# Reordering of the token-embedding tail: coarse-level matmuls, their evacuation, and the fusion matmul's accumulation order across TensorE, ScalarE, VectorE and the weight-load queue

A Trainium2 kernel in raw Bass, reviewed for correctness before it was run.

## The reference

~~~python
import numpy as np
import jax
import jax.numpy as jnp
def _softmax(x, axis=-1):
    return jax.nn.softmax(x, axis=axis)
def _gelu(x):
    return jax.nn.gelu(x, approximate=True)
def _silu(x):
    return jax.nn.silu(x)
def _sigmoid(x):
    return jax.nn.sigmoid(x)
def _layernorm(x, axis=-1, eps=1e-05):
    m = jnp.mean(x, axis=axis, keepdims=True)
    v = jnp.var(x, axis=axis, keepdims=True)
    return (x - m) / jnp.sqrt(v + eps)
def _scatter_add(tgt, idx, src, axis=0):
    return tgt.at[idx].add(src)
def _segment_sum(src, seg, n):
    return jax.ops.segment_sum(src, seg, n)
kernel_name = 'mk_vit_tower_d1_tok_img768_r4_696f25'
def setup_inputs(seed: int=0):
    np.random.seed(seed)
    _w = jnp.asarray
    def _rec_inputs():
        import jax
        import jax.numpy as jnp
        _rk = jax.random.key(seed)
        x = -0.000596345 + 1.00056 * jax.random.normal(jax.random.fold_in(_rk, 1), (2, 3, 64, 64), jnp.float32)
        return x
    x = _rec_inputs()
    def _L0_tok_setup():
        import jax, jax.numpy as jnp
        import numpy as np
        B = 16
        IMG = 64
        CH = 3
        EMBED = 64
        GP = 16
        PRE = [1, 2, 4]
        N_LEVELS = 3
        FUSED = EMBED * N_LEVELS
        def hilbert_flat_indices(n):
            t = np.arange(n * n, dtype=np.int64)
            x = np.zeros(n * n, dtype=np.int64)
            y = np.zeros(n * n, dtype=np.int64)
            s = 1
            while s < n:
                rx = 1 & t // 2
                ry = 1 & (t ^ rx)
                swap = ry == 0
                flip = swap & (rx == 1)
                x = np.where(flip, s - 1 - x, x)
                y = np.where(flip, s - 1 - y, y)
                x2 = np.where(swap, y, x)
                y2 = np.where(swap, x, y)
                x, y = (x2, y2)
                x = x + s * rx
                y = y + s * ry
                t = t // 4
                s *= 2
            return y * n + x
        def _level(x, idx, W, b, p, gp):
            Bsz, C, H, _ = x.shape
            h = H // p
            t = x.reshape(Bsz, C, h, p, h, p).transpose(0, 2, 4, 3, 5, 1).reshape(Bsz, h * h, p * p * C)
            t = t[:, idx]
            t = t.reshape(Bsz, h * h // gp, gp * p * p * C)
            return t @ W.T + b
        def _interp_linear(x, n_out):
            L = x.shape[1]
            pos = (jnp.arange(n_out, dtype=jnp.float32) + 0.5) * (L / n_out) - 0.5
            pos = jnp.clip(pos, 0.0, L - 1)
            i0 = jnp.floor(pos).astype(jnp.int32)
            i1 = jnp.minimum(i0 + 1, L - 1)
            w = (pos - i0).astype(x.dtype)
            return x[:, i0] * (1.0 - w)[None, :, None] + x[:, i1] * w[None, :, None]
        key = jax.random.key(seed)
        ks = jax.random.split(key, 9)
        inp = {'x': jax.random.normal(ks[0], (B, CH, IMG, IMG), jnp.float32)}
        for i, p in enumerate(PRE):
            din = CH * p * p * GP
            inp[f'W{i}'] = jax.random.normal(ks[1 + 2 * i], (EMBED, din), jnp.float32) * din ** (-0.5)
            inp[f'b{i}'] = jax.random.normal(ks[2 + 2 * i], (EMBED,), jnp.float32) * 0.02
        inp['Wf'] = jax.random.normal(ks[7], (FUSED, FUSED), jnp.float32) * FUSED ** (-0.5)
        inp['bf'] = jax.random.normal(ks[8], (FUSED,), jnp.float32) * 0.02
        for i, p in enumerate(PRE):
            inp[f'idx{i}'] = jnp.asarray(hilbert_flat_indices(IMG // p), jnp.int32)
        return inp
    _L0_tok_all = _L0_tok_setup()
    _L0_tok_in = {k: v for k, v in _L0_tok_all.items() if k in ('W0', 'b0', 'W1', 'b1', 'W2', 'b2', 'Wf', 'bf', 'idx0', 'idx1', 'idx2')}
    del _L0_tok_all
    def _L0_attn_setup():
        import jax, jax.numpy as jnp
        import numpy as np
        key = jax.random.key(seed)
        ks = jax.random.split(key, 4)
        B, S, D = (8, 512, 192)
        lim = (6.0 / (D + D)) ** 0.5
        Z = jax.random.normal(ks[0], (B, S, D), dtype=jnp.float32)
        Wq = jax.random.uniform(ks[1], (D, D), dtype=jnp.float32, minval=-lim, maxval=lim)
        Wk = jax.random.uniform(ks[2], (D, D), dtype=jnp.float32, minval=-lim, maxval=lim)
        Wv = jax.random.uniform(ks[3], (D, D), dtype=jnp.float32, minval=-lim, maxval=lim)
        bq = jnp.zeros((D,), dtype=jnp.float32)
        bk = jnp.zeros((D,), dtype=jnp.float32)
        bv = jnp.zeros((D,), dtype=jnp.float32)
        return {'Z': Z, 'Wq': Wq, 'bq': bq, 'Wk': Wk, 'bk': bk, 'Wv': Wv, 'bv': bv}
    _L0_attn_all = _L0_attn_setup()
    _L0_attn_in = {k: v for k, v in _L0_attn_all.items() if k in ('Wq', 'bq', 'Wk', 'bk', 'Wv', 'bv')}
    del _L0_attn_all
    def _L0_ffn_setup():
        import jax, jax.numpy as jnp
        import numpy as np
        E, C, F, K = (8, 192, 768, 2)
        key = jax.random.key(seed)
        k0, k1, k2, k3 = jax.random.split(key, 4)
        B, T = (8, 512)
        return {'x': jax.random.normal(k0, (B, T, C), jnp.float32), 'router_w': jax.random.normal(k1, (E, C), jnp.float32) * 0.02, 'w1': jax.random.normal(k2, (E, C, F), jnp.float32) * 0.02, 'b1': jnp.zeros((E, F), jnp.float32), 'w2': jax.random.normal(k3, (E, F, C), jnp.float32) * 0.02, 'b2': jnp.zeros((E, C), jnp.float32)}
    _L0_ffn_all = _L0_ffn_setup()
    _L0_ffn_in = {k: v for k, v in _L0_ffn_all.items() if k in ('router_w', 'w1', 'b1', 'w2', 'b2')}
    del _L0_ffn_all
    return {'x': x, 'L0_tok_W0': _L0_tok_in['W0'], 'L0_tok_b0': _L0_tok_in['b0'], 'L0_tok_W1': _L0_tok_in['W1'], 'L0_tok_b1': _L0_tok_in['b1'], 'L0_tok_W2': _L0_tok_in['W2'], 'L0_tok_b2': _L0_tok_in['b2'], 'L0_tok_Wf': _L0_tok_in['Wf'], 'L0_tok_bf': _L0_tok_in['bf'], 'L0_tok_idx0': _L0_tok_in['idx0'], 'L0_tok_idx1': _L0_tok_in['idx1'], 'L0_tok_idx2': _L0_tok_in['idx2'], 'L0_attn_Wq': _L0_attn_in['Wq'], 'L0_attn_bq': _L0_attn_in['bq'], 'L0_attn_Wk': _L0_attn_in['Wk'], 'L0_attn_bk': _L0_attn_in['bk'], 'L0_attn_Wv': _L0_attn_in['Wv'], 'L0_attn_bv': _L0_attn_in['bv'], 'L0_ffn_router_w': _L0_ffn_in['router_w'], 'L0_ffn_w1': _L0_ffn_in['w1'], 'L0_ffn_b1': _L0_ffn_in['b1'], 'L0_ffn_w2': _L0_ffn_in['w2'], 'L0_ffn_b2': _L0_ffn_in['b2']}
def reference(x, L0_tok_W0, L0_tok_b0, L0_tok_W1, L0_tok_b1, L0_tok_W2, L0_tok_b2, L0_tok_Wf, L0_tok_bf, L0_tok_idx0, L0_tok_idx1, L0_tok_idx2, L0_attn_Wq, L0_attn_bq, L0_attn_Wk, L0_attn_bk, L0_attn_Wv, L0_attn_bv, L0_ffn_router_w, L0_ffn_w1, L0_ffn_b1, L0_ffn_w2, L0_ffn_b2):
    import jax
    import jax.numpy as jnp
    def _L0_tok_ref(x, W0, b0, W1, b1, W2, b2, Wf, bf, idx0, idx1, idx2):
        import jax, jax.numpy as jnp
        import numpy as np
        B = 16
        IMG = 64
        CH = 3
        EMBED = 64
        GP = 16
        PRE = [1, 2, 4]
        N_LEVELS = 3
        FUSED = EMBED * N_LEVELS
        def hilbert_flat_indices(n):
            t = np.arange(n * n, dtype=np.int64)
            x = np.zeros(n * n, dtype=np.int64)
            y = np.zeros(n * n, dtype=np.int64)
            s = 1
            while s < n:
                rx = 1 & t // 2
                ry = 1 & (t ^ rx)
                swap = ry == 0
                flip = swap & (rx == 1)
                x = np.where(flip, s - 1 - x, x)
                y = np.where(flip, s - 1 - y, y)
                x2 = np.where(swap, y, x)
                y2 = np.where(swap, x, y)
                x, y = (x2, y2)
                x = x + s * rx
                y = y + s * ry
                t = t // 4
                s *= 2
            return y * n + x
        def _level(x, idx, W, b, p, gp):
            Bsz, C, H, _ = x.shape
            h = H // p
            t = x.reshape(Bsz, C, h, p, h, p).transpose(0, 2, 4, 3, 5, 1).reshape(Bsz, h * h, p * p * C)
            t = t[:, idx]
            t = t.reshape(Bsz, h * h // gp, gp * p * p * C)
            return t @ W.T + b
        def _interp_linear(x, n_out):
            L = x.shape[1]
            pos = (jnp.arange(n_out, dtype=jnp.float32) + 0.5) * (L / n_out) - 0.5
            pos = jnp.clip(pos, 0.0, L - 1)
            i0 = jnp.floor(pos).astype(jnp.int32)
            i1 = jnp.minimum(i0 + 1, L - 1)
            w = (pos - i0).astype(x.dtype)
            return x[:, i0] * (1.0 - w)[None, :, None] + x[:, i1] * w[None, :, None]
        Ws = [(idx0, W0, b0, PRE[0]), (idx1, W1, b1, PRE[1]), (idx2, W2, b2, PRE[2])]
        outs = [_level(x, idx, W, b, p, GP) for idx, W, b, p in Ws]
        n_tokens = outs[0].shape[1]
        outs = [outs[0]] + [_interp_linear(o, n_tokens) for o in outs[1:]]
        y = jnp.concatenate(outs, axis=-1)
        return y @ Wf.T + bf
    def _L0_attn_ref(Z, Wq, bq, Wk, bk, Wv, bv):
        import jax, jax.numpy as jnp
        import numpy as np
        D = Z.shape[-1]
        scale = 1.0 / D ** 0.5
        Q = jnp.einsum('bsd,ed->bse', Z, Wq) + bq
        K = jnp.einsum('bsd,ed->bse', Z, Wk) + bk
        V = jnp.einsum('bsd,ed->bse', Z, Wv) + bv
        scores = jnp.einsum('bqd,bkd->bqk', Q, K) * scale
        attn = jax.nn.softmax(scores, axis=-1)
        Z_hat = jnp.einsum('bqk,bkd->bqd', attn, V)
        return Z_hat
    def _L0_ffn_ref(x, router_w, w1, b1, w2, b2):
        import jax, jax.numpy as jnp
        import numpy as np
        E, C, F, K = (8, 192, 768, 2)
        B, T, Cc = x.shape
        flat = x.reshape(-1, Cc)
        logits = flat @ router_w.T
        probs = jax.nn.softmax(logits.astype(jnp.float32), axis=-1)
        top_w, top_i = jax.lax.top_k(probs, K)
        top_w = (top_w / top_w.sum(-1, keepdims=True)).astype(x.dtype)
        out = jnp.zeros_like(flat)
        for e in range(E):
            w_e = jnp.sum(top_w * (top_i == e), axis=-1)[:, None]
            h = jax.nn.gelu(flat @ w1[e] + b1[e], approximate=False)
            out = out + w_e * (h @ w2[e] + b2[e])
        return out.reshape(B, T, Cc)
    h = _L0_tok_ref(x, L0_tok_W0, L0_tok_b0, L0_tok_W1, L0_tok_b1, L0_tok_W2, L0_tok_b2, L0_tok_Wf, L0_tok_bf, L0_tok_idx0, L0_tok_idx1, L0_tok_idx2)
    h = h + _L0_attn_ref(_layernorm(h, axis=-1), L0_attn_Wq, L0_attn_bq, L0_attn_Wk, L0_attn_bk, L0_attn_Wv, L0_attn_bv)
    h = h + _L0_ffn_ref(_layernorm(h, axis=-1), L0_ffn_router_w, L0_ffn_w1, L0_ffn_b1, L0_ffn_w2, L0_ffn_b2)
    return h
_drawn_inputs = setup_inputs
def setup_inputs(seed=0):
    import zlib
    import numpy as np
    out = dict(_drawn_inputs(seed))
    spreads = {'L0_attn_bq': (0.0, 0.364),
     'L0_attn_bk': (0.0, 0.8),
     'L0_attn_bv': (0.0, 0.1),
     'L0_ffn_b1': (0.0, 0.349),
     'L0_ffn_b2': (0.0, 0.1)}
    factors = {}
    for name, (base, spread) in spreads.items():
        noise = np.random.default_rng([zlib.crc32(name.encode()), seed]).standard_normal(out[name].shape)
        drawn = base * np.exp(spread * noise) if base else spread * noise
        out[name] = jnp.asarray(drawn.astype(out[name].dtype))
    for name, factor in factors.items():
        out[name] = (out[name] * factor).astype(out[name].dtype)
    return out
~~~

## The kernel before

This version passed the check below.

Parts that the change does not touch are left out, as marked.

~~~python
import numpy as np
import concourse.bass as bass
from concourse import mybir
from contextlib import ExitStack
BATCH, CHANNELS, IMAGE = 2, 3, 64
GROUP = 16
EMBED, LEVELS = 64, 3
MODEL = EMBED * LEVELS
EXPERTS, HIDDEN = 8, 768
SEQ = IMAGE * IMAGE // GROUP
TOKENS = BATCH * SEQ
PATCHES = [4096, 1024, 256]
LEVEL_TOKENS = [n // GROUP for n in PATCHES]
FEATURES = [3, 12, 48]
P = 128
LOW = 256
GATHER_ROWS = 48
B1 = 64
ROWS = B1 + GATHER_ROWS
PICKS = PATCHES[0]
PIECE = 512
PIECES = PICKS // PIECE
SPANS = [(0, 1), (1, 2), (2, 4), (4, 6), (6, 8)]
ROWS_IN = [0, PATCHES[1] // P, PATCHES[2] // P]
SPLIT = [0, GROUP // ROWS_IN[1], GROUP // ROWS_IN[2]]
GF = [0, ROWS_IN[1] * FEATURES[1], ROWS_IN[2] * FEATURES[2]]
TOKEN_TILES = TOKENS // P
C0, C1 = P, MODEL - P
XG = MODEL + C1
ROW = XG + EXPERTS
SLOT_TILES = 2 * TOKENS // P + EXPERTS - 1
TABLE = 2 * (SLOT_TILES // 2 + 1)
FK = HIDDEN // P
NH = HIDDEN // 2
W1 = HIDDEN + NH + FK
FIRST = 2 * TOKENS // P
YS = 4
EPS = 1e-5
K_LOW = 0
K_HIGH = K_LOW + 2
K_TOKEN = K_HIGH + LEVELS
K_HALF = K_TOKEN + TOKEN_TILES
K_ROW = K_HALF + TOKEN_TILES
K_LOWER = K_ROW + 1
K_SIGN = K_LOWER + 1
K_IDENT = K_SIGN + 2
K_TRI = K_IDENT + P
K_IOTA = K_TRI + P
K_UP1 = K_IOTA + P
K_UP2 = K_UP1 + SEQ
K_END = K_UP2 + SEQ
A_Q, A_K, A_V, A_R = 0, MODEL + 1, 2 * (MODEL + 1), 3 * MODEL + 2
A_END = A_R + EXPERTS
def build(nc, xt, idx, rows, row_idx, we, fuse, bf, attn, w1, b1, w2, b2, consts, out):
    F, R, I32, U32, U16, U8, BF = (mybir.dt.float32, mybir.dt.float32r, mybir.dt.int32, mybir.dt.uint32,
                                   mybir.dt.uint16, mybir.dt.uint8, mybir.dt.bfloat16)
    ALU, ACT, AX = mybir.AluOpType, mybir.ActivationFunctionType, mybir.AxisListType
    ctx = ExitStack()
    with ctx:
        def sb(name, shape, dt=F):
            return ctx.enter_context(nc.sbuf_tensor(name, shape, dt))
        def sem(name):
            return ctx.enter_context(nc.semaphore(name))
        z2_dram = nc.dram_tensor("z2_dram", (TOKENS, ROW), F).ap()
        K = sb("K", [P, K_END])
# ... lines 66 to 69 left out
        def cut(space, start, *dims):
            view = space[:, start:start + int(np.prod(dims))]
            names = " ".join("abc"[:len(dims)])
            return view.rearrange(f"p ({names}) -> p {names}", **dict(zip("abc", dims))) if len(dims) > 1 else view
        probs = cut(arena, 0, TOKEN_TILES, SEQ)
        probs_t = cut(arena, 1024, TOKEN_TILES, 2, P)
# ... lines 76 to 140 left out
        with ExitStack() as front:
            def fsb(name, shape, dt=F):
                return front.enter_context(nc.sbuf_tensor(name, shape, dt))
# ... lines 144 to 148 left out
            we_sb = fsb("we_sb", [P, GROUP, EMBED])
            row_at = fsb("row_at", [P, sum(ROWS_IN)], I32)
            picked_rows = [None] + [fsb(f"picked_rows{l}", [P, ROWS_IN[l], BATCH * FEATURES[l]]) for l in (1, 2)]
            packed = [None] + [fsb(f"packed{l}", [P, BATCH, GF[l]]) for l in (1, 2)]
            rows_t = [None] + [fsb(f"rows_t{l}", [GF[l], BATCH, P]) for l in (1, 2)]
# ... lines 154 to 162 left out
        bank = [ctx.enter_context(nc.psum_tensor(f"bank{i}", [P, 512], F)) for i in range(8)]
        k_in, kmat_in, wf_in = sem("k_in"), sem("kmat_in"), sem("wf_in")
        x_in, row_at_in = sem("x_in"), sem("row_at_in")
        we_in = [sem(f"we_in{level}") for level in range(LEVELS)]
        rows_in = [None] + [sem(f"rows_in{level}") for level in (1, 2)]
        rows_packed, rows_psum, rows_sb = sem("rows_packed"), sem("rows_psum"), sem("rows_sb")
        attn_in, misc_in, w1_in, w2_in = sem("attn_in"), sem("misc_in"), sem("w1_in"), sem("w2_in")
        pick_in = [sem(f"pick_in{i}") for i in range(len(SPANS))]
        ones_ready, dv, gp_set = sem("ones_ready"), sem("dv"), sem("gp_set")
        xtab_ready, onehot_ready, picked_psum, picked_sb = (sem("xtab_ready"), sem("onehot_ready"),
                                                            sem("picked_psum"), sem("picked_sb"))
        tok_psum, tok_sb, cat_psum, cat_sb = sem("tok_psum"), sem("tok_sb"), sem("cat_psum"), sem("cat_sb")
        qk_psum, qk_sb = sem("qk_psum"), sem("qk_sb")
        h_psum, h_ready, var_ready, rstd_ready = sem("h_psum"), sem("h_ready"), sem("var_ready"), sem("rstd_ready")
# ... lines 177 to 179 left out
            for name in ("l0_cat_sb", "zt_sb", "q_sb", "v_ready", "pt_sb", "z2t_sb"))
        score_psum, nmax_ready, probs_ready = sem("score_psum"), sem("nmax_ready"), sem("probs_ready")
        pt_psum, pv_psum = sem("pt_psum"), sem("pv_psum")
        var2_ready, rstd2_ready, z2_ready = sem("var2_ready"), sem("rstd2_ready"), sem("z2_ready")
        z2_stored, z2t_psum, logit_psum = sem("z2_stored"), sem("z2t_psum"), sem("logit_psum")
        gates_stored = sem("gates_stored")
        gap_ready, egap_ready, member_ready, rank_psum = (sem("gap_ready"), sem("egap_ready"),
                                                          sem("member_ready"), sem("rank_psum"))
        gidx_ready, expert_ready = sem("gidx_ready"), sem("expert_ready")
        in_tile_ready, in_row_ready = sem("in_tile_ready"), sem("in_row_ready")
        payload_ready, table_psum, table_ready = sem("payload_ready"), sem("table_psum"), sem("table_ready")
        comb_ready, comb_psum, comb_sb, init_psum, init_sb = (sem("comb_ready"), sem("comb_psum"), sem("comb_sb"),
                                                              sem("init_psum"), sem("init_sb"))
        table_loaded = sem("table_loaded")
        b1_in, b1_psum, b1_ready = sem("b1_in"), sem("b1_psum"), sem("b1_ready")
        out_stored = sem("out_stored")
        gather_done = [sem(f"gather_done{i}") for i in range(SLOT_TILES)]
        xt_psum, xt_copied, w1_staged = sem("xt_psum"), sem("xt_copied"), sem("w1_staged")
        up_psum, gelu_done = sem("up_psum"), sem("gelu_done")
        y_psum, y_ready, scatter_done = sem("y_psum"), sem("y_ready"), sem("scatter_done")
        span_of = [i for i, (lo, hi) in enumerate(SPANS) for _ in range(lo, hi)]
        def image(b):
            return slice(SEQ * b, SEQ * (b + 1))
        w1_flat = w1_sb[:, :, :].rearrange("p e f -> p (e f)")
        def up_bank(j, k):
            return bank[4 * (j % 2) + k // 3][:, P * (k % 3):P * (k % 3 + 1)]
        block = ctx.enter_context(nc.Block())
        @block.sync
        def _(sp):
            def load_picks(i):
                lo, hi = (PIECE * n for n in SPANS[i])
                sp.dma_start(picks[:, lo:hi], idx[lo:hi].partition_broadcast(P)).then_inc(pick_in[i], 16)
            sp.dma_start(K[:, 0:K_IDENT], consts[:, 0:K_IDENT]).then_inc(k_in, 16)
            sp.dma_start(xtab[:, :, :], xt).then_inc(x_in, 16)
            for i in range(2):
                load_picks(i)
            f, highs = FEATURES[0], GATHER_ROWS // FEATURES[0]
            src = we[0].rearrange("f g e -> f (g e)")[None, :, :].to_broadcast([highs, f, GROUP * EMBED])
            for b in range(BATCH):
                dst = we_sb[B1 * b:B1 * b + GATHER_ROWS, :, :].rearrange("r g e -> r (g e)")
                sp.dma_start(dst, src).then_inc(we_in[0], 16)
            load_picks(2)
            sp.dma_start(K[:, K_IDENT:K_END], consts[:, K_IDENT:K_END]).then_inc(kmat_in, 16)
            for i in range(3, len(SPANS)):
                load_picks(i)
            for b in range(BATCH):
                sp.dma_start(fuse_sb[B1 * b:B1 * b + EMBED, :], fuse).then_inc(wf_in, 16)
            sp.dma_start(bf_sb[:, :], bf.partition_broadcast(P)).then_inc(wf_in, 16)
            sp.dma_start(attn0[:, :], attn[0:C0, :]).then_inc(attn_in, 16)
            sp.dma_start(attn1[:, :], attn[C0:MODEL + 1, :]).then_inc(attn_in, 16)
            sp.dma_start(b2_sb[:, :], b2).then_inc(misc_in, 16)
            sp.dma_start(b1_rows[:, :], b1.rearrange("e (k p) -> (e k) p", p=P)).then_inc(b1_in, 16)
            sp.wait_ge(rows_in[1], 16 * ROWS_IN[1])
            for e in range(0, EXPERTS, 2):
                w1e = w1[e:e + 2, :, :].rearrange("e c f -> c e f")
                sp.dma_start(w1_sb[:, e:e + 2, 0:HIDDEN], w1e[0:C0, :, :]).then_inc(w1_in, 16)
                for half in range(2):
                    sp.dma_start(w1_sb[C1 * half:C1 * (half + 1), e:e + 2, HIDDEN:HIDDEN + NH],
                                 w1e[C0:MODEL, :, NH * half:NH * (half + 1)]).then_inc(w1_in, 16)
            for e in range(0, EXPERTS, 2):
                sp.dma_start(w2_sb[:, e * FK * MODEL:(e + 2) * FK * MODEL].rearrange("p (k c) -> p k c", c=MODEL),
                             w2[e:e + 2, :, :].rearrange("e (k p) c -> p (e k) c", p=P)).then_inc(w2_in, 16)
            for t in range(TOKEN_TILES):
                sp.wait_ge(z2_ready, t + 1)
                rows = slice(t * P, (t + 1) * P)
                sp.dma_start(z2_dram[rows, 0:MODEL], z2[:, t, :]).then_inc(z2_stored, 16)
                sp.dma_start(z2_dram[rows, MODEL:XG], z2[:, t, C0:MODEL]).then_inc(z2_stored, 16)
            sp.wait_ge(comb_ready, 1)
            sp.dma_start(z2_dram.rearrange("(t p) c -> p t c", p=P)[:, :, XG:ROW],
                         comb[:, :, :]).then_inc(gates_stored, 16)
            for b in range(BATCH):
                sp.wait_ge(init_sb, b + 1)
                sp.dma_start(out.rearrange("(t p) c -> p t c", p=P)[:, 2 * b:2 * b + 2, :],
                             out_init[:, 2 * b:2 * b + 2, :]).then_inc(out_stored, 16)
            sp.wait_ge(out_stored, 16 * BATCH)
        @block.gpsimd
        def _(pool):
            pool.wait_ge(row_at_in, 16)
            col = 0
            for level in (2, 1):
                for i in range(ROWS_IN[level]):
                    nc.gpsimd.indirect_dma_start(
                        out=picked_rows[level][:, i, :], out_offset=None, in_=rows[level],
                        in_offset=bass.IndirectOffsetOnAxis(row_at[:, col:col + 1].bitcast(U32), 0)
                    ).then_inc(rows_in[level], 16)
                    col += 1
            pool.wait_ge(kmat_in, 16)
            nc.gpsimd.tensor_copy(tri_b[:, :], tri).then_inc(gp_set, 1)
            half = K[:, K_HALF:K_HALF + 2]
            def inverse_root(b, variance, done):
                pool.wait_ge(variance, b + 1)
                nc.gpsimd.tensor_tensor(rstd[:, 2 * b:2 * b + 2], vareps[:, 2 * b:2 * b + 2], half,
                                        ALU.pow).then_inc(done, 1)
            for b in range(BATCH):
                inverse_root(b, var_ready, rstd_ready)
            for b in range(BATCH):
                inverse_root(b, var2_ready, rstd2_ready)
            def gather(j):
                nc.gpsimd.indirect_dma_start(
                    out=xg[j][:, :], out_offset=None, in_=z2_dram,
                    in_offset=bass.IndirectOffsetOnAxis(gidx[:, j:j + 1].bitcast(U32), 0)
                ).then_inc(gather_done[j], 16)
            def scatter(j):
                nc.gpsimd.indirect_dma_start(
                    out=out, out_offset=bass.IndirectOffsetOnAxis(sidx[:, j:j + 1].bitcast(U32), 0),
                    in_=ys[j % YS][:, :], in_offset=None, bounds_check=TOKENS - 1, oob_is_err=False,
                    compute_op=ALU.add).then_inc(scatter_done, 16)
            pool.wait_ge(in_tile_ready, 1)
            nc.gpsimd.tensor_tensor(
                payload[:, :, :, :], in_tile[:, :, :, :],
                K[:, None, K_TOKEN:K_TOKEN + TOKEN_TILES, None].to_broadcast([P, 2, TOKEN_TILES, TABLE]),
                ALU.mult).then_inc(payload_ready, 1)
            pool.wait_ge(z2_stored, 16 * 2 * TOKEN_TILES)
            pool.wait_ge(gates_stored, 16)
            pool.wait_ge(gidx_ready, 1)
            for j in range(FIRST):
                gather(j)
            pool.wait_ge(expert_ready, 1)
            used = pool.value_load(tiles_used[0:1, 0:1], min_val=FIRST, max_val=SLOT_TILES)
            pool.wait_ge(table_ready, 1)
            pool.wait_ge(out_stored, 16 * BATCH)
            def add_rows(j):
                if j:
                    pool.wait_ge(scatter_done, 16 * j)
                pool.wait_ge(y_ready, j + 1)
                scatter(j)
            for j in range(SLOT_TILES):
                if j < FIRST:
                    add_rows(j)
                else:
                    with pool.If(j < used):
                        add_rows(j)
                if j + FIRST < SLOT_TILES:
                    with pool.If(j + FIRST < used):
                        gather(j + FIRST)
            pool.wait_ge(scatter_done, 16 * used)
            pool.nop()
        @block.scalar
        def _(act):
            act.dma_start(row_at[:, :], row_idx).then_inc(row_at_in, 16)
            act.wait_ge(pick_in[1], 16)
            for level in (2, 1):
                act.dma_start(we_rows[level][:, :, :], we[level]).then_inc(we_in[level], 16)
            act.wait_ge(k_in, 16)
            nc.scalar.activation(egap[:, :], K[:, K_HALF:K_HALF + TOKEN_TILES], ACT.Exp).then_inc(table_loaded, 1)
            for n, level in enumerate((2, 1)):
                act.wait_ge(rows_in[level], 16 * ROWS_IN[level])
                nc.scalar.copy(packed[level][:, :, :].rearrange("p b (i f) -> p b i f", f=FEATURES[level]),
                               picked_rows[level][:, :, :].rearrange("p i (b f) -> p b i f", b=BATCH)
                               ).then_inc(rows_packed, 1)
                act.wait_ge(rows_psum, n + 1)
                nc.scalar.copy(rows_t[level][:, :, :], bank[2 + n][0:GF[level], 0:BATCH * P].rearrange(
                    "p (b t) -> p b t", b=BATCH)).then_inc(rows_sb, 1)
                act.wait_ge(tok_psum, n + 1)
                for b in range(BATCH):
                    r = slice(B1 * b, B1 * b + LEVEL_TOKENS[level])
                    nc.scalar.copy(t12[r, level - 1, :], bank[6 + b][r, EMBED * n:EMBED * (n + 1)]).then_inc(tok_sb, 1)
            act.wait_ge(wf_in, 16 * 3)
            for level in (2, 1):
                act.wait_ge(cat_psum, 3 - level)
                nc.scalar.activation(cat[:, level, :], bank[4 - level][:, SEQ:2 * SEQ], ACT.Identity,
                                     bias=ebias[:, level:level + 1]).then_inc(cat_sb, 1)
            act.wait_ge(cat_psum, 3)
            nc.scalar.activation(cat[0:EMBED, 0, :], bank[4][0:EMBED, 0:SEQ], ACT.Identity,
                                 bias=ebias[0:EMBED, 0:1]).then_inc(l0_cat_sb[0], 1)
            act.wait_ge(qk_psum, 1)
            nc.scalar.mul(qk0[:, :], bank[6][0:C0, 256:257 + MODEL], float(MODEL) ** -0.5).then_inc(qk_sb, 1)
            nc.scalar.mul(qk1[:, :], bank[7][0:C1 + 1, 256:257 + MODEL], float(MODEL) ** -0.5).then_inc(qk_sb, 1)
            act.wait_ge(b1_psum, 1)
            nc.scalar.copy(w1_sb[:, :, HIDDEN + NH:W1],
                           bank[4][:, 0:EXPERTS * FK].rearrange("p (e k) -> p e k", k=FK)).then_inc(b1_ready, 1)
            act.wait_ge(zt_psum, 1)
            nc.scalar.copy(zt0[:, image(0)], bank[2][:, 0:SEQ])
            nc.scalar.copy(zt1[0:C1, image(0)], bank[2][0:C1, SEQ:2 * SEQ]).then_inc(zt_sb[0], 1)
            act.wait_ge(q_psum, 1)
            nc.scalar.copy(qt0[:, image(0)], bank[6][:, 0:SEQ])
            nc.scalar.copy(qt1[:, image(0)], bank[6][0:C1 + 1, SEQ:2 * SEQ]).then_inc(q_sb[0], 1)
            act.wait_ge(v_psum, 1)
            nc.scalar.copy(v_sb[:, 0:2, :], bank[4][:, 0:2 * MODEL]).then_inc(v_ready[0], 1)
            for t in range(TOKEN_TILES):
                act.wait_ge(nmax_ready, t // 2 + 1)
                nc.scalar.activation(probs[:, t, :], bank[t // 2][:, SEQ * (t % 2):SEQ * (t % 2 + 1)], ACT.Exp,
                                     bias=nmax[:, t:t + 1], accum_out=esum[:, t:t + 1]).then_inc(probs_ready, 1)
            act.wait_ge(pt_psum, 2)
            nc.scalar.copy(probs_t[:, 2:4, :, :], bank[3][:, :]).then_inc(pt_sb[1], 1)
            for b in range(BATCH):
                act.wait_ge(z2t_psum, b + 1)
                nc.scalar.copy(z2t0[:, image(b)], bank[6 + b][:, 0:SEQ]).then_inc(z2t_sb[b], 1)
                if b == 0:
                    nc.scalar.copy(z2t1[:, image(b)], bank[2][0:C1, 0:SEQ]).then_inc(z2t_sb[b], 1)
            act.wait_ge(gap_ready, BATCH)
            nc.scalar.activation(egap[:, :], gap[:, :], ACT.Exp).then_inc(egap_ready, 1)
            act.wait_ge(comb_psum, 1)
            nc.scalar.copy(comb_t[:, :], bank[1][0:EXPERTS, :]).then_inc(comb_sb, 1)
            def gelu(j):
                act.wait_ge(up_psum, j + 1)
                if j >= 2:
                    act.wait_ge(y_psum, j - 1)
                for k in range(FK):
                    nc.scalar.activation(hid_t[j % 2][:, k, :], up_bank(j, k), ACT.Gelu,
                                         bias=w1_own[j % 2][:, HIDDEN + NH + k:HIDDEN + NH + k + 1]
                                         ).then_inc(gelu_done, 1)
            act.wait_ge(expert_ready, 1)
            used = act.value_load(tiles_used[0:1, 0:1], min_val=FIRST, max_val=SLOT_TILES)
            for j in range(SLOT_TILES):
                if j < FIRST:
                    gelu(j)
                else:
                    with act.If(j < used):
                        gelu(j)
            act.nop()
        @block.vector
        def _(dve):
            chain = [0]
            def link(ins):
                chain[0] += 1
                ins.then_inc(dv, 1)
                dve.wait_ge(dv, chain[0])
            nc.vector.memset(ones_b[:, :], 1.0).then_inc(ones_ready, 1)
            nc.vector.memset(zt1[C1:C1 + 1, :], 1.0).then_inc(gp_set, 1)
            nc.vector.memset(ones9[:, :], 1.0)
            nc.vector.memset(ntile[:, 0:1], 0).then_inc(gp_set, 1)
            dve.wait_ge(x_in, 16)
            link(nc.vector.tensor_copy(xtab_hi[:, :, :], xtab[:, :, :]))
            nc.vector.tensor_tensor(xtab_lo[:, :, :], xtab[:, :, :], xtab_hi[:, :, :].bitcast(F),
                                    ALU.subtract).then_inc(xtab_ready, 1)
            dve.wait_ge(k_in, 16)
            def make_onehot(n):
                at = slice(PIECE * n, PIECE * (n + 1))
                dve.wait_ge(pick_in[span_of[n]], 16)
                if n >= 2:
                    dve.wait_ge(picked_psum, n - 1)
                for k in range(2):
                    nc.vector.tensor_scalar(onehot[:, n % 2, k, :], pick_bytes[:, at, 0],
                                            K[:, K_LOW + k:K_LOW + k + 1], None,
                                            ALU.is_equal).then_inc(onehot_ready, 1)
            def mask_high(n):
                at = slice(PIECE * n, PIECE * (n + 1))
                dve.wait_ge(picked_psum, n + 1)
                nc.vector.scalar_tensor_tensor(
                    out=gathered[0:ROWS, at], in0=pick_bytes[0:ROWS, at, 1],
                    scalar=K[0:ROWS, K_HIGH:K_HIGH + 1], in1=bank[n % 2][0:ROWS, :],
                    op0=ALU.is_equal, op1=ALU.mult).then_inc(picked_sb, 1)
            make_onehot(0)
            for n in range(1, PIECES):
                make_onehot(n)
                mask_high(n - 1)
            mask_high(PIECES - 1)
            dve.wait_ge(wf_in, 16 * 3)
            dve.wait_ge(cat_psum, 3)
            r = slice(B1, B1 + EMBED)
            nc.vector.tensor_scalar(cat[r, 0, :], bank[5][r, 0:SEQ], ebias[r, 0:1], None,
                                    ALU.add).then_inc(l0_cat_sb[1], 1)
            def statistics(src, b, ready):
                for t in range(2 * b, 2 * b + 2):
                    last = nc.vector.bn_stats(stats[:, t, :], src[:, t, :])
                link(last)
                for t in range(2 * b, 2 * b + 2):
                    last = nc.vector.bn_aggr(mv[:, t, :], stats[:, t, :])
                link(last)
                nc.vector.tensor_scalar(vareps[:, 2 * b:2 * b + 2], mv[:, 2 * b:2 * b + 2, 1], EPS, None,
                                        ALU.add).then_inc(ready, 1)
            def normalize(src, b, rstd_done, dst, done):
                dve.wait_ge(rstd_done, b + 1)
                for t in range(2 * b, 2 * b + 2):
                    nc.vector.tensor_scalar(dst[:, t, :], src[:, t, :], mv[:, t, 0:1], rstd[:, t:t + 1],
                                            ALU.subtract, ALU.mult).then_inc(done, 1)
            def residual(b):
                dve.wait_ge(h_psum, b + 1)
                for t in range(2 * b, 2 * b + 2):
                    last = nc.vector.tensor_tensor(h[:, t, :], bank[t][:, 0:MODEL], bf_sb[:, :], ALU.add)
                link(last)
            residual(0)
            statistics(h, 0, var_ready)
            residual(1)
            normalize(h, 0, rstd_ready, z, z_ready)
            statistics(h, 1, var_ready)
            normalize(h, 1, rstd_ready, z, z_ready)
            dve.wait_ge(gp_set, 3)
            dve.wait_ge(zt_psum, 2)
            nc.vector.tensor_copy(zt0[:, image(1)], bank[3][:, 0:SEQ])
            nc.vector.tensor_copy(zt1[0:C1, image(1)], bank[3][0:C1, SEQ:2 * SEQ]).then_inc(zt_sb[1], 1)
            def negative_maximum(b):
                dve.wait_ge(score_psum, b + 1)
                nc.vector.tensor_reduce(nmax[:, 2 * b:2 * b + 2], bank[b][:, :].rearrange("p (t k) -> p t k", t=2),
                                        AX.X, ALU.max, negate=True).then_inc(nmax_ready, 1)
            negative_maximum(0)
            dve.wait_ge(q_psum, 2)
            nc.vector.tensor_copy(qt0[:, image(1)], bank[7][:, 0:SEQ])
            nc.vector.tensor_copy(qt1[:, image(1)], bank[7][0:C1 + 1, SEQ:2 * SEQ]).then_inc(q_sb[1], 1)
            dve.wait_ge(v_psum, 2)
            nc.vector.tensor_copy(v_sb[:, 2:4, :], bank[5][:, 0:2 * MODEL]).then_inc(v_ready[1], 1)
            dve.wait_ge(pt_psum, 1)
            nc.vector.tensor_copy(probs_t[:, 0:2, :, :], bank[2][:, :]).then_inc(pt_sb[0], 1)
            negative_maximum(1)
            def attended_rows(b):
                tiles = slice(2 * b, 2 * b + 2)
                dve.wait_ge(probs_ready, 2 * b + 2)
                link(nc.vector.reciprocal(rsum[:, tiles], esum[:, tiles]))
                dve.wait_ge(pv_psum, b + 1)
                for t in range(2 * b, 2 * b + 2):
                    last = nc.vector.scalar_tensor_tensor(
# ... lines 482 to 597 left out
            for j in range(FIRST, SLOT_TILES + 2):
                if j < SLOT_TILES:
                    with dve.If(j < used):
                        advance(j)
                    with dve.Else():
                        if j - 2 < FIRST:
                            scale_rows(j - 2)
                        else:
                            with dve.If(j - 2 < used):
                                scale_rows(j - 2)
                            dve.nop()
                else:
                    with dve.If(j - 2 < used):
                        scale_rows(j - 2)
            dve.nop()
        @block.tensor
        def _(pe):
            def keep_warm(n, bank_n):
                for _ in range(n):
                    nc.tensor.matmul(bank[bank_n][:, :], ones_b[:, 0:P], ones_b[:, :], start=True, stop=True)
            pe.wait_ge(ones_ready, 1)
            keep_warm(13, 0)
            def pick(n):
                if n == 0:
                    pe.wait_ge(xtab_ready, 1)
                else:
                    pe.wait_ge(picked_sb, max(n - 1, 1))
                for k in range(2):
                    pe.wait_ge(onehot_ready, 2 * n + k + 1)
                    for part, tab in enumerate((xtab_hi, xtab_lo)):
                        last = nc.tensor.matmul(bank[n % 2][0:ROWS, :], tab[:, k, :], onehot[:, n % 2, k, :],
                                                start=(k == 0 and part == 0), stop=(k == 1 and part == 1))
                last.then_inc(picked_psum, 1)
            def fine_level(groups):
                for g in groups:
                    for b in range(BATCH):
                        r = slice(B1 * b, B1 * b + GATHER_ROWS)
                        c = g * SEQ
                        last = nc.tensor.matmul(bank[4 + b][B1 * b:B1 * b + EMBED, 0:SEQ], we_sb[r, g, :],
                                                gathered[r, c:c + SEQ], start=(g == 0), stop=(g == GROUP - 1))
                return last
            def rows_transposed(level):
                pe.wait_ge(rows_packed, 3 - level)
                for b in range(BATCH):
                    last = nc.tensor.transpose(bank[4 - level][0:GF[level], P * b:P * (b + 1)],
                                               packed[level][:, b, :], ident)
                last.then_inc(rows_psum, 1)
            def coarse_tokens(level):
                n, nt = 2 - level, LEVEL_TOKENS[level]
                pe.wait_ge(we_in[level], 16)
                pe.wait_ge(rows_sb, n + 1)
                for b in range(BATCH):
                    for g in range(SPLIT[level]):
                        last = nc.tensor.matmul(bank[6 + b][B1 * b:B1 * b + nt, EMBED * n:EMBED * (n + 1)],
                                                rows_t[level][:, b, nt * g:nt * (g + 1)], we_rows[level][:, g, :],
                                                start=(g == 0), stop=(g == SPLIT[level] - 1))
                last.then_inc(tok_psum, 1)
            def raise_level(level):
                col = K_UP1 if level == 1 else K_UP2
                pe.wait_ge(tok_sb, 2 * (3 - level))
                for b in range(BATCH):
                    r = slice(B1 * b, B1 * b + LEVEL_TOKENS[level])
                    last = nc.tensor.matmul(bank[4 - level][B1 * b:B1 * (b + 1), SEQ:2 * SEQ], t12[r, level - 1, :],
                                            K[r, col:col + SEQ], start=True, stop=True)
                last.then_inc(cat_psum, 1)
            pick(0)
            keep_warm(4, 7)
            for n in range(PIECES):
                if n + 1 < PIECES:
                    pick(n + 1)
                else:
                    raise_level(1)
                pe.wait_ge(picked_sb, n + 1)
                if n == 0:
                    pe.wait_ge(we_in[0], 16 * BATCH)
                last = fine_level(range(2 * n, 2 * n + 2))
                if n == 3:
                    pe.wait_ge(kmat_in, 16)
                    rows_transposed(2)
                elif n == 4:
                    coarse_tokens(2)
                elif n == 5:
                    raise_level(2)
                    rows_transposed(1)
                elif n == 6:
                    coarse_tokens(1)
            last.then_inc(cat_psum, 1)
            pe.wait_ge(wf_in, 16 * 3)
            pe.wait_ge(cat_sb, 2)
            for level in (2, 1, 0):
                for b in range(BATCH):
                    if level == 0:
                        pe.wait_ge(l0_cat_sb[b], 1)
                    r = slice(B1 * b, B1 * b + EMBED)
                    for half in range(2):
                        last = nc.tensor.matmul(bank[2 * b + half][:, 0:MODEL],
                                                cat[r, level, P * half:P * (half + 1)], wf_sb[r, level, :],
                                                start=(level == 2), stop=(level == 0))
                    if level == 0:
                        last.then_inc(h_psum, 1)
            def transposes(b, src, done, bank_n, signal):
                pe.wait_ge(done, 2 * b + 2)
                for half in range(2):
                    t, c = 2 * b + half, P * half
                    nc.tensor.transpose(bank[bank_n][:, c:c + P], src[:, t, 0:C0], ident)
                    last = nc.tensor.transpose(bank[bank_n][0:C1, SEQ + c:SEQ + c + P], src[:, t, C0:MODEL], ident)
                last.then_inc(signal, 1)
            def queries(b):
                pe.wait_ge(qk_sb, 2)
                pe.wait_ge(zt_sb[b], 1)
                for n, cols in enumerate((slice(0, C0), slice(C0, MODEL + 1))):
                    o = bank[6 + b][0:cols.stop - cols.start, SEQ * n:SEQ * (n + 1)]
                    nc.tensor.matmul(o, qk0[:, cols], zt0[:, image(b)], start=True, stop=False)
                    last = nc.tensor.matmul(o, qk1[:, cols], zt1[:, image(b)], start=False, stop=True)
                last.then_inc(q_psum, 1)
            def values_of(b):
                for half in range(2):
                    t = 2 * b + half
                    o = bank[4 + b][:, MODEL * half:MODEL * (half + 1)]
                    nc.tensor.matmul(o, zt0[:, P * t:P * (t + 1)], wv0[:, :], start=True, stop=False)
                    last = nc.tensor.matmul(o, zt1[:, P * t:P * (t + 1)], wv1[:, :], start=False, stop=True)
                last.then_inc(v_psum, 1)
            def scores(b):
                pe.wait_ge(q_sb[b], 1)
                for half in range(2):
                    t = 2 * b + half
                    o = bank[b][:, SEQ * half:SEQ * (half + 1)]
                    nc.tensor.matmul(o, qt0[:, P * t:P * (t + 1)], zt0[:, image(b)], start=True, stop=False)
                    last = nc.tensor.matmul(o, qt1[:, P * t:P * (t + 1)], zt1[:, image(b)], start=False, stop=True)
                last.then_inc(score_psum, 1)
            def probs_transposed(b):
                for half in range(2):
                    t = 2 * b + half
                    pe.wait_ge(probs_ready, t + 1)
                    for k in range(2):
                        c = P * (2 * half + k)
                        last = nc.tensor.transpose(bank[2 + b][:, c:c + P], probs[:, t, P * k:P * (k + 1)], ident)
                last.then_inc(pt_psum, 1)
            def attended(b):
                pe.wait_ge(v_ready[b], 1)
                pe.wait_ge(pt_sb[b], 1)
                for half in range(2):
                    t = 2 * b + half
                    for k in range(2):
                        last = nc.tensor.matmul(bank[4 + b][:, MODEL * half:MODEL * (half + 1)],
                                                probs_t[:, t, k, :], v_sb[:, 2 * b + k, :],
                                                start=(k == 0), stop=(k == 1))
                last.then_inc(pv_psum, 1)
            pe.wait_ge(b1_in, 16)
            nc.tensor.transpose(bank[4][:, 0:EXPERTS * FK], b1_rows[:, :],
                                ident[0:EXPERTS * FK, 0:EXPERTS * FK]).then_inc(b1_psum, 1)
# ... lines 749 to 879 left out
            for j in range(FIRST, SLOT_TILES + 2):
                if j < SLOT_TILES:
                    with pe.If(j < used):
                        advance(j)
                    with pe.Else():
                        if j - 2 < FIRST:
                            down(j - 2)
                        else:
                            with pe.If(j - 2 < used):
                                down(j - 2)
                            pe.nop()
                else:
                    with pe.If(j - 2 < used):
                        down(j - 2)
            pe.nop()
def kernel(**inputs):
# ... lines 896 to 910 left out
    for level, p in ((2, 4), (1, 2)):
        n, f = ROWS_IN[level], FEATURES[level]
        arrays[f"rows{level}"] = patches(level, p).reshape(PATCHES[level], BATCH * f)
        at = a[f"L0_tok_idx{level}"].reshape(LEVEL_TOKENS[level], SPLIT[level], n)
# ... lines 915 to 955 left out
    for name, array in arrays.items():
        array = np.ascontiguousarray(array)
        feeds[f"in_{name}"] = array
        aps[name] = nc.dram_tensor(f"in_{name}", array.shape, mybir.dt.from_np(array.dtype), kind="ExternalInput").ap()
    out = nc.dram_tensor("out", (TOKENS, MODEL), mybir.dt.float32, kind="ExternalOutput").ap()
# ... lines 961 to 965 left out
~~~

## The change

The change takes the slow level-1 path (row gather, transpose, coarse tokens, interpolation) off the critical path of the fine level. Level 1's transposes move one piece later, and its coarse and raise matmuls move behind the fine-level loop. The fusion matmul then accumulates levels in the order 2, 0, 1, so it can start before level 1 has been evacuated. The SP queue also stops waiting for the level-1 gather before it streams the expert weights.

~~~diff
--- before.py
+++ after.py
@@ -228,9 +228,8 @@
             sp.dma_start(attn0[:, :], attn[0:C0, :]).then_inc(attn_in, 16)
             sp.dma_start(attn1[:, :], attn[C0:MODEL + 1, :]).then_inc(attn_in, 16)
             sp.dma_start(b2_sb[:, :], b2).then_inc(misc_in, 16)
             sp.dma_start(b1_rows[:, :], b1.rearrange("e (k p) -> (e k) p", p=P)).then_inc(b1_in, 16)
-            sp.wait_ge(rows_in[1], 16 * ROWS_IN[1])
             for e in range(0, EXPERTS, 2):
                 w1e = w1[e:e + 2, :, :].rearrange("e c f -> c e f")
                 sp.dma_start(w1_sb[:, e:e + 2, 0:HIDDEN], w1e[0:C0, :, :]).then_inc(w1_in, 16)
                 for half in range(2):
@@ -334,15 +333,17 @@
                 for b in range(BATCH):
                     r = slice(B1 * b, B1 * b + LEVEL_TOKENS[level])
                     nc.scalar.copy(t12[r, level - 1, :], bank[6 + b][r, EMBED * n:EMBED * (n + 1)]).then_inc(tok_sb, 1)
             act.wait_ge(wf_in, 16 * 3)
-            for level in (2, 1):
-                act.wait_ge(cat_psum, 3 - level)
+            def raised(level, count):
+                act.wait_ge(cat_psum, count)
                 nc.scalar.activation(cat[:, level, :], bank[4 - level][:, SEQ:2 * SEQ], ACT.Identity,
                                      bias=ebias[:, level:level + 1]).then_inc(cat_sb, 1)
-            act.wait_ge(cat_psum, 3)
+            raised(2, 1)
+            act.wait_ge(cat_psum, 2)
             nc.scalar.activation(cat[0:EMBED, 0, :], bank[4][0:EMBED, 0:SEQ], ACT.Identity,
                                  bias=ebias[0:EMBED, 0:1]).then_inc(l0_cat_sb[0], 1)
+            raised(1, 3)
             act.wait_ge(qk_psum, 1)
             nc.scalar.mul(qk0[:, :], bank[6][0:C0, 256:257 + MODEL], float(MODEL) ** -0.5).then_inc(qk_sb, 1)
             nc.scalar.mul(qk1[:, :], bank[7][0:C1 + 1, 256:257 + MODEL], float(MODEL) ** -0.5).then_inc(qk_sb, 1)
             act.wait_ge(b1_psum, 1)
@@ -425,9 +426,9 @@
                 make_onehot(n)
                 mask_high(n - 1)
             mask_high(PIECES - 1)
             dve.wait_ge(wf_in, 16 * 3)
-            dve.wait_ge(cat_psum, 3)
+            dve.wait_ge(cat_psum, 2)
             r = slice(B1, B1 + EMBED)
             nc.vector.tensor_scalar(cat[r, 0, :], bank[5][r, 0:SEQ], ebias[r, 0:1], None,
                                     ALU.add).then_inc(l0_cat_sb[1], 1)
             def statistics(src, b, ready):
@@ -664,10 +665,8 @@
             keep_warm(4, 7)
             for n in range(PIECES):
                 if n + 1 < PIECES:
                     pick(n + 1)
-                else:
-                    raise_level(1)
                 pe.wait_ge(picked_sb, n + 1)
                 if n == 0:
                     pe.wait_ge(we_in[0], 16 * BATCH)
                 last = fine_level(range(2 * n, 2 * n + 2))
@@ -677,24 +676,26 @@
                 elif n == 4:
                     coarse_tokens(2)
                 elif n == 5:
                     raise_level(2)
+                elif n == 6:
                     rows_transposed(1)
-                elif n == 6:
-                    coarse_tokens(1)
             last.then_inc(cat_psum, 1)
+            coarse_tokens(1)
+            raise_level(1)
             pe.wait_ge(wf_in, 16 * 3)
-            pe.wait_ge(cat_sb, 2)
-            for level in (2, 1, 0):
+            for n, level in enumerate((2, 0, 1)):
+                if level:
+                    pe.wait_ge(cat_sb, 3 - level)
                 for b in range(BATCH):
                     if level == 0:
                         pe.wait_ge(l0_cat_sb[b], 1)
                     r = slice(B1 * b, B1 * b + EMBED)
                     for half in range(2):
                         last = nc.tensor.matmul(bank[2 * b + half][:, 0:MODEL],
                                                 cat[r, level, P * half:P * (half + 1)], wf_sb[r, level, :],
-                                                start=(level == 2), stop=(level == 0))
-                    if level == 0:
+                                                start=(n == 0), stop=(n == 2))
+                    if n == 2:
                         last.then_inc(h_psum, 1)
             def transposes(b, src, done, bank_n, signal):
                 pe.wait_ge(done, 2 * b + 2)
                 for half in range(2):
~~~

## The check

The check is the build for the chip, then a run in the instruction-level simulator with its race detector on. The run must end, and the outputs must be finite and agree with the reference within bounds. The ways it can end:

A. it passes
B. a data race: two accesses to the same memory (SBUF, PSUM or DRAM) that nothing orders, a PSUM bank conflict among them
C. a semaphore race: a wait that different increments can meet, or an increment or clear that is not ordered with a wait and can change what the wait sees
D. deadlock or hang: instructions wait on each other for ever, whether the build finds the cycle, the simulator stops, or the run times out
E. NaN or inf turns up in an output or on the way
F. wrong values: finite, but they differ from the reference by more than the check allows
G. a read of memory that was never written or still holds another tile's data, or an access out of bounds
H. the build refuses the kernel: no space, an operand or instruction that the hardware rules do not allow, or a check of the builder such as low-precision accumulation
I. the chip stops the program with an error

## The review, before the run

**Counts on `cat_psum`.** The increments now come as `raise_level(2)` → 1, the last fine matmul → 2, and `raise_level(1)` → 3, all from TensorE in program order. ScalarE waits 1, 2, 3 (`raised(2, 1)`, level 0, `raised(1, 3)`) and VectorE waits 2. Every wait names the right producer.

**Counts on `cat_sb`, `l0_cat_sb`, `h_psum`.** `cat_sb` reaches 1 after level 2 and 2 after level 1. TensorE waits `3 - level`, giving 1 and 2. Level 0 waits on `l0_cat_sb[b]`. `h_psum` is raised at `n == 2`, twice in all, and `residual(b)` waits `b + 1`. Safe.

**Deadlock.** ScalarE blocks on `tok_psum` 2 until `coarse_tokens(1)`, which follows the fine loop. That loop needs `picked_sb` from VectorE, which needs nothing from ScalarE there. `rows_transposed(1)` needs `rows_packed` 2, which ScalarE produces after `coarse_tokens(2)` at n == 4. `raise_level(1)` needs `tok_sb` 4, issued before any later ScalarE wait. No cycle.

**Removed SP wait.** `w1_sb` was already loaded while pick and mask work was in flight, because the old wait covered only the gather's completion. It therefore could not have protected the other front buffers. The b1 columns are disjoint from the DMA columns. Safe as far as the code shows.

**Accumulation flags.** `start=(n == 0)` and `stop=(n == 2)` give one start per bank. No other TensorE start hits banks 0–3 between the first and third level. The sum order changes only by rounding.

**Banks 4–7.** ScalarE reads bank 4 and VectorE reads bank 5 at `cat_psum` 2. TensorE is then on banks 6/7 (`coarse_tokens(1)`) and bank 3. The level-2 reads of banks 6/7 are closed by `tok_sb` 2 at n == 5.

**Banks 0 and 1.** `picked_sb` 8 closes VectorE's last reads before fusion.

**Bank 2.** It holds level 2's raised tokens in columns 256:512. Fusion waits for `cat_sb` 1, so the read is over.

**Bank 3 (least trust).** `raise_level(1)` writes `bank[4 - level][..., SEQ:2 * SEQ]`, that is bank 3 columns 256:512 on all 128 partitions. ScalarE reads it in `raised(1, 3)`, its third evacuation.

Fusion writes `bank[2 * b + half][:, 0:MODEL]`. For b = 1, half = 1 this is also bank 3, columns 0:192, all 128 partitions. The old code held every fusion matmul behind `pe.wait_ge(cat_sb, 2)`, which covered the bank 3 read.

Now the level-2 trip waits only for `cat_sb` 1. The level-0 trip waits only for `l0_cat_sb[b]`, of which ScalarE raises `l0_cat_sb[0]` before `raised(1, 3)`. The wait for 2 comes at the third trip. Two TensorE writes into bank 3 (n = 0 and n = 1) are thus unordered against ScalarE's read of bank 3.

The bytes are disjoint, so values would survive. Even the `start` clears bits, not data. But the Trainium skill's PSUM page makes a bank × 32-partition quadrant the unit of collision, whatever columns are touched, and a TensorE write against a ScalarE read is one of the listed pairs. All four quadrants are shared here.

The overlap is plausible in time as well. ScalarE does about 0.4 µs for level 2, then about the same for level 0, then reads bank 3 for about 0.4 µs. The level-0 fusion matmul on bank 3 is released by the very increment that precedes that read. The visible old code keeps engines apart by bank throughout, for example the alternating `bank[n % 2]` of `pick` and `mask_high`.

The remaining doubt is whether the race detector works by bank or by byte. By byte, this version passes.

Chances: A 19%, B 74%, C 1%, D 2%, E 0.5%, F 1.5%, G 1%, H 0.5%, I 0.5%.

Forecast: B.

## The result

The version failed with a data race.

~~~text
PsumBankConflict: PSUM bank conflict (core 0): Activation READ(bank3) and the earlier PE WRITE(bank3) both use PSUM bank 3, partitions 0-31, and nothing orders them: the earlier instruction is PE instruction #113 and engine Activation is only synchronized with PE instructions through #109. Two engines may not access one 2048-byte PSUM bank within the same 32-partition quadrant at the same time, reads included and whether or not their bytes overlap (here partitions 0-127 on PE and 0-127 on Activation): the bank is one single-ported RAM per partition and the hardware does not arbitrate. On trn2 the NEFF runs to completion and NRT reports TRAINIUM_NC_ERROR_TYPE_PSUM_COLLISION (NRT_EXEC_COMPLETED_WITH_ERR, code 1004), a colliding read can return corrupted data and a colliding Activation or DVE write is mostly dropped; measured for every pairing of a PE write, an Activation read or write and a DVE read or write in one block, clean across quadrants and across banks. Order the two with a semaphore wait, or put them on different banks. (neuron-cc's scheduler fences such pairs, in a pass concourse does not run; Tile serializes the accesses to each PSUM bank.)
Prior Instruction I-1464 :  PE Matmult out=[dt.float32@bank3_set:[[512, 128], [1, 192]]] in=[dt.float32@fuse_sb_set+37440:[[579, 64], [1, 192]], dt.float32@cat_set+49792:[[768, 64], [1, 128]]] start_tensor_calc=True stop_tensor_calc=False tile_size=(64, 128) tile_position=(64, 0) 
Current Instruction I-371 : ACT Activation wait:S[cat_psum]>=3 out=[dt.float32@cat_set+256:[[768, 128], [1, 256]]] in=[dt.float32@bank3_set+256:[[512, 128], [1, 256]], dt.float32@fuse_sb_set+577:[[579, 128], [1, 1]], 1, 0] func=ActivationFunctionType.Identity  update:S[cat_sb]++1
~~~

## The repair

A later version passed the same check. Against the failing version:

~~~diff
--- before.py
+++ after.py
@@ -330,19 +330,19 @@
                 nc.scalar.copy(rows_t[level][:, :, :], bank[2 + n][0:GF[level], 0:BATCH * P].rearrange(
                     "p (b t) -> p b t", b=BATCH)).then_inc(rows_sb, 1)
                 act.wait_ge(tok_psum, n + 1)
                 for b in range(BATCH):
                     r = slice(B1 * b, B1 * b + LEVEL_TOKENS[level])
                     nc.scalar.copy(t12[r, level - 1, :], bank[6 + b][r, EMBED * n:EMBED * (n + 1)]).then_inc(tok_sb, 1)
             act.wait_ge(wf_in, 16 * 3)
             def raised(level, count):
                 act.wait_ge(cat_psum, count)
-                nc.scalar.activation(cat[:, level, :], bank[4 - level][:, SEQ:2 * SEQ], ACT.Identity,
+                nc.scalar.activation(cat[:, level, :], bank[2 if level == 2 else 6][:, SEQ:2 * SEQ], ACT.Identity,
                                      bias=ebias[:, level:level + 1]).then_inc(cat_sb, 1)
             raised(2, 1)
             act.wait_ge(cat_psum, 2)
             nc.scalar.activation(cat[0:EMBED, 0, :], bank[4][0:EMBED, 0:SEQ], ACT.Identity,
                                  bias=ebias[0:EMBED, 0:1]).then_inc(l0_cat_sb[0], 1)
             raised(1, 3)
             act.wait_ge(qk_psum, 1)
             nc.scalar.mul(qk0[:, :], bank[6][0:C0, 256:257 + MODEL], float(MODEL) ** -0.5).then_inc(qk_sb, 1)
             nc.scalar.mul(qk1[:, :], bank[7][0:C1 + 1, 256:257 + MODEL], float(MODEL) ** -0.5).then_inc(qk_sb, 1)
@@ -652,19 +652,19 @@
                         last = nc.tensor.matmul(bank[6 + b][B1 * b:B1 * b + nt, EMBED * n:EMBED * (n + 1)],
                                                 rows_t[level][:, b, nt * g:nt * (g + 1)], we_rows[level][:, g, :],
                                                 start=(g == 0), stop=(g == SPLIT[level] - 1))
                 last.then_inc(tok_psum, 1)
             def raise_level(level):
                 col = K_UP1 if level == 1 else K_UP2
                 pe.wait_ge(tok_sb, 2 * (3 - level))
                 for b in range(BATCH):
                     r = slice(B1 * b, B1 * b + LEVEL_TOKENS[level])
-                    last = nc.tensor.matmul(bank[4 - level][B1 * b:B1 * (b + 1), SEQ:2 * SEQ], t12[r, level - 1, :],
+                    last = nc.tensor.matmul(bank[2 if level == 2 else 6][B1 * b:B1 * (b + 1), SEQ:2 * SEQ], t12[r, level - 1, :],
                                             K[r, col:col + SEQ], start=True, stop=True)
                 last.then_inc(cat_psum, 1)
             pick(0)
             keep_warm(4, 7)
             for n in range(PIECES):
                 if n + 1 < PIECES:
                     pick(n + 1)
                 pe.wait_ge(picked_sb, n + 1)
                 if n == 0:
~~~

## Which parts matter

Each of these was run through the same check:

- only the part of the repair at lines 339 to 339 (from `nc.scalar.activation(cat[:, level, :], bank[4 - level][:, SEQ:2 * SEQ]`) of the failing version: read memory that it had not written, or went out of bounds ("RuntimeError: Attempt to read data for psum tensor bank6 (id: 7) accessed memory that's uninitialized")
- only the part of the repair at lines 661 to 661 (from `last = nc.tensor.matmul(bank[4 - level][B1 * b:B1 * (b + 1), SEQ:2 * S`) of the failing version: read memory that it had not written, or went out of bounds ("RuntimeError: Attempt to read data for psum tensor bank3 (id: 4) accessed memory that's uninitialized")

## Why

**The fault.** Two uses of bank 3 collide. `raise_level(1)` writes `bank[4 - level][B1 * b:B1 * (b + 1), SEQ:2 * SEQ]`, which is bank 3, columns 256:512, over all 128 partitions in its two trips. ScalarE reads those columns in `raised(1, 3)`. The fusion loop writes `bank[2 * b + half][:, 0:MODEL]`, which for b = 1, half = 1 is bank 3, columns 0:192.

The sharing is old. The earlier version kept it safe with `pe.wait_ge(cat_sb, 2)` ahead of every fusion matmul, so both coarse levels had left PSUM by then. The change split that wait into `pe.wait_ge(cat_sb, 3 - level)` inside the loop and moved level 1 to the last trip. The wait for 2 now comes only at n = 2, after the writes of trips n = 0 and n = 1.

**How the message comes about.** TensorE finishes `raise_level(1)`, whose last matmul raises `cat_psum` to 3. ScalarE's read waits on exactly that increment, so it knows of TensorE's work up to that matmul, which fits "through #109". TensorE goes on into fusion with level 2, for which `cat_sb` 1 suffices.

That trip's matmuls, counted from there, are b = 0 half 0, b = 0 half 1, b = 1 half 0 and b = 1 half 1. The fourth is #113 and writes bank 3.

The operands agree. The stationary operand starts at `cat_set+49792` with a 768-element row: 64 × 768 + 640, and 640 = 2 × 256 + 128. That is partition 64, level 2, half 1. `start_tensor_calc=True` with `stop_tensor_calc=False` is trip n = 0. ScalarE's output at `cat_set+256` is level 1.

The columns are disjoint, but the rule goes by bank and quadrant.

**The repair.** Both lines replace `bank[4 - level]` by `bank[2 if level == 2 else 6]`. Level 2 stays on bank 2, where `cat_sb` 1 already covers it. Level 1 moves to bank 6.

There, `coarse_tokens(1)` has written columns 64:128. ScalarE's copies of those finish before `tok_sb` reaches 4, which `raise_level(1)` awaits. Fusion uses only banks 0 to 3. By the time TensorE passes the last fusion trip it has waited for `cat_sb` 2, so the bank 6 read is over. This cures the conflict and keeps the early start of fusion.

**The runs of parts.** Neither line works alone.

- With only the ScalarE line, ScalarE reads bank 6 columns 256:512 that nothing has written, and the tool names `bank6`.
- With only the TensorE line, ScalarE still reads bank 3 columns 256:512, now unwritten, because `rows_transposed(1)` fills only columns 0:256. The tool names `bank3`.

Producer and consumer must move together.

**What has no part in it.** The removed SP wait, the renumbered `cat_psum` waits and the moved `rows_transposed(1)` stay unchanged in the passing version. The accumulation flags stay too.

**Not settled.** The run stopped at its first conflict. The n = 1 write to bank 3 is unordered by the same reading, but no run names it. Putting `pe.wait_ge(cat_sb, 2)` back before the loop should also order the pair, at the cost of the overlap (not run). The query-key matmuls into bank 6 lie in left-out lines; TensorE's lines up to and including the fusion loop are all printed, so those matmuls come after it and after the wait for `cat_sb` 2.

## On a chip

Yes, if the accesses overlap in time, which is plausible: ScalarE's `l0_cat_sb[0]` lets TensorE go on to the level-0 trip, and ScalarE's next activation is the bank 3 read. The Trainium skill's page "PSUM — Partial Sum Buffer" reports that a TensorE write against a ScalarE read on one bank and quadrant raises `PSUM_COLLISION` (status 1004), disjoint columns included, and that colliding reads mostly return wrong data, so the level-1 part of `cat` could be corrupted. This kernel was not run on a chip.

## The review in hindsight

The forecast was right, and so was the place: bank 3, `raised(1, 3)` against the fusion writes. The deciding step was to compute `bank[4 - level]` and `bank[2 * b + half]` as numbers, and then to ask which of the two `cat_sb` counts each trip still waits for. The review named trip n = 0, which the tool reported.

One statement was wrong and one was incomplete.

"The bytes are disjoint, so values would survive" contradicts the rule the review cites next. The Trainium skill's PSUM page says colliding reads mostly get wrong data, and that accesses to disjoint columns of a bank collide too.

"The level-0 fusion matmul on bank 3 is released by the very increment that precedes that read" leaves out a gate. The bank 3 write belongs to b = 1, which also waits for `l0_cat_sb[1]`, raised by VectorE; ScalarE's `l0_cat_sb[0]` gates it through TensorE's program order. VectorE needs `wf_in` and `cat_psum` 2 for its part, while ScalarE must first evacuate level 1's coarse tokens and level 2, so the increment that the review named is probably the later one. The n = 0 trip of the reported pair waits for no `l0_cat_sb` at all.

The stated doubt, bank or byte, is settled by the message: "whether or not their bytes overlap".

## What to carry to other kernels

When one wait is split or moved later so that work can start earlier, list every bank the newly released matmuls write and every read the old wait covered, not just the operand it was named after. Compare PSUM users by bank and 32-partition quadrant; disjoint columns do not separate two engines. When a buffer moves to another bank, move writer and reader together: each half alone read unwritten PSUM here.
